# A change to a kernel

A Trainium2 kernel in raw Bass. Each change is traced through the code before it is run; then its result is given, and at the end why.

## The inputs

From the reference program:

~~~python
kernel_name = 'mk_vit_tower_cls_d1_tok_img768_r4_b27b77'
~~~

The reference program's inputs, by name, type and shape:

~~~text
x: float32 [64, 3, 224, 224]
cls_tok: float32 [1, 1, 192]
L0_tok_W_proj: float32 [192, 768]
L0_tok_b_proj: float32 [192]
L0_attn_wq: float32 [4, 192, 192]
L0_attn_wk: float32 [4, 192, 192]
L0_attn_wv: float32 [4, 192, 192]
L0_attn_wo: float32 [4, 192, 192]
L0_attn_w_gate: float32 [192, 768]
L0_attn_w_up: float32 [192, 768]
L0_ffn_gate_w: float32 [192, 4]
L0_ffn_gate_b: float32 [4]
L0_ffn_gate_center: float32 [4]
L0_ffn_w1: float32 [4, 192, 768]
L0_ffn_b1: float32 [4, 768]
L0_ffn_w2: float32 [4, 768, 192]
L0_ffn_b2: float32 [4, 192]
~~~

## The kernel

This version passes the check below. Parts that the changes do not touch are left out, as marked.

~~~python
from contextlib import ExitStack
import concourse.bass as bass
from concourse import mybir
F32 = mybir.dt.float32
F16 = mybir.dt.float16
U32 = mybir.dt.uint32
I32 = mybir.dt.int32
ALU = mybir.AluOpType
ACT = mybir.ActivationFunctionType
AX_X = mybir.AxisListType.X
IMGS = 64
PAIR = 2
STEPS = IMGS // PAIR
TOK = 197
TP = PAIR * TOK
D = 192
KB = 96
DB = D // KB
PATCH = 768
PKT = PATCH // 128
Z_BLOCKS = ((0, 128), (128, D - 128))
E = 4
HD = 16
G = E * D // KB
HG = KB // HD
HU = HG // 2
HP = HG // 2
QKP = E * D // 128
OB = E * D // 128
TERMS = ((0, 0), (1, 0), (1, 1), (2, 1), (3, 2), (4, 2), (4, 3), (5, 3))
KS, QS = 3, 2
VW = 2 * HD + 1
WIN = 64
# ... lines 34 to 47 stand in the diff
MASK_ID = 16384.0
LN_EPS = 1e-5
TOKENS = IMGS * TOK
# ... lines 51 to 54 left out
CAP = TOKENS + TS
# ... lines 56 to 60 left out
TPP = TP + 128 - ROWS[1]
W1N, W2N = 2 * 2 * HID, 2 * HM * D
WREC = W1N + W2N
def tile_of(tt):
# ... lines 65 to 71 stand in the diff
              masks, before, ids0, fill, table, out):
    rec_d = nc.dram_tensor("rec_d", (REC_ROWS, REC), F32, kind="Internal").ap()
    wx_d = nc.dram_tensor("wx_d", (E, 128, WREC), F16, kind="Internal").ap()
    bx_d = nc.dram_tensor("bx_d", (E, 2, D), F16, kind="Internal").ap()
    with ExitStack() as ctx:
        def sb(name, shape, dt=F32):
            return ctx.enter_context(nc.sbuf_tensor(name, shape, dt))
        attention = ExitStack()
        def sb1(name, shape, dt=F32):
            return attention.enter_context(nc.sbuf_tensor(name, shape, dt))
        def sem(name):
            return ctx.enter_context(nc.semaphore(name))
        ident_s = sb("ident_s", [128, 128])
# ... lines 85 to 89 left out
        wqkv_s = sb1("wqkv_s", [128, 2, 3, 2, E * D], F16)
        wgu_s = sb1("wgu_s", [128, 2, OB, 2 * D], F16)
        w1_s = sb1("w1_s", [128, 2, 2, E, HID], F16)
        w2_s = sb1("w2_s", [128, 2, E, HM, D], F16)
        gate_s = sb1("gate_s", [128, 2, 2, E], F16)
        b2_s = sb1("b2_s", [E, 2, D], F16)
        tok_bias_s = sb1("tok_bias_s", [128, 2, D])
# ... lines 97 to 103 stand in the diff
        z = sb1("z", [128, 4, D])
        rec = sb1("rec", [128, 4, REC])
        h, z2 = rec[:, :, 0:D], rec[:, :, D:IDC]
        rec_id = rec[:].bitcast(U32)[:, :, IDC]
        zt1 = sb1("zt1", [128, 3, TP], F16)
        zt2 = sb1("zt2", [128, 3, TPP], F16)
# ... lines 110 to 114 left out
        qt_f = sb1("qt_f", [128, 2 * QKP * TP], F16)
        kt_f = sb1("kt_f", [128, max(2 * QKP * TP, 2 * G * 2 * D)], F16)
        stacks_f = sb1("stacks_f", [128, (KS * HG + QS * HP) * TP], F16)
        v_f = sb1("v_f", [128, PAIR * 3 * E * 12 * VW], F16)
        qt = qt_f[:].rearrange("p (g s t) -> p g s t", s=2, g=QKP)
        kt = kt_f[:, 0:2 * QKP * TP].rearrange("p (g s t) -> p g s t", s=2, g=QKP)
        kst = stacks_f[:, 0:KS * HG * TP].rearrange("p (b h t) -> p b h t", b=KS, h=HG)
# ... lines 122 to 139 stand in the diff
        o_e = w2_s[:].rearrange("p s e m d -> p (s e m d)").bitcast(F32)[:, 0:2 * 4 * 2 * D].rearrange(
            "p (b t d) -> p b t d", b=2, t=4)
        lg = sb1("lg", [128, 4, E])
        top = sb1("top", [128, 4, 1])
        onehot = sb1("onehot", [128, 4, E], F16)
# ... lines 145 to 151 left out
        x_raw = sb1("x_raw", [128, PKT, TP])[:]
        bank = [ctx.enter_context(nc.psum_tensor(f"bank{n}", [128, 512], F32)) for n in range(8)]
        const_in = sem("const_in")
        stage_in = sem("stage_in")
        x_in = sem("x_in")
        y_out = sem("y_out")
        split_hi = sem("split_hi")
        split_lo = sem("split_lo")
        merge_mm = sem("merge_mm")
# ... lines 161 to 167 stand in the diff
        nums = sorted(s.num for s in S.values())
        assert nums == list(range(nums[0], nums[0] + len(nums)))
        per_turn = range(nums[0], nums[-1] + 1)
# ... lines 171 to 193 left out
        def product(psum, passes):
            for n, (stat, mov) in enumerate(passes):
                mm = nc.tensor.matmul(psum, stat, mov, start=(n == 0), stop=(n == len(passes) - 1))
            return mm
        PATCH_BANK, PATCH_PARTS = 7, 6
# ... lines 199 to 205 stand in the diff
            return bank[PROJ_BANK[n]][:, 0:2 * D if proj[n][0] == "v" else TP]
        def proj_target(n, part):
            kind, j = proj[n]
            if kind == "v":
                half, img, _, _ = tile_of(j // 2)
                return v[:, img, 2 * half, 24 * (j % 2):24 * (j % 2) + 24, part * HD:part * HD + HD]
            return (kt if kind == "k" else qt)[:, j, part, :]
# ... lines 213 to 217 left out
        def project_in(pe, n):
            kind, j = proj[n]
            if kind == "v":
                _, _, c0, _ = tile_of(j // 2)
# ... lines 222 to 228 left out
            product(proj_psum(n), passes).then_inc(S["proj_mm"], 1)
        def project_hi(act, n, first=0):
            act.wait_ge(S["proj_mm"], n - first + 1)
            nc.scalar.activation(proj_target(n, 0), proj_src(n), ACT.Copy, scale=proj_scale(n)
                                 ).then_inc(S["proj_hi"], 1)
        def project_lo(dve, n, first=0):
            dve.wait_ge(S["proj_hi"], n - first + 1)
            nc.vector.scalar_tensor_tensor(out=proj_target(n, 1), in0=proj_src(n), scalar=proj_scale(n),
                                           in1=proj_target(n, 0), op0=ALU.mult, op1=ALU.subtract
                                           ).then_inc(S["proj_lo"], 1)
        def stack_queries(sp, g, done):
            j0, p = place_of(g)
            for b in range(3):
                sp.dma_start(qst[32 * b:32 * b + 32, g % QS], qt[32 * p:32 * p + 32, j0:j0 + HP, (0, 0, 1)[b]]
                             ).then_inc(S[done], 16)
        def stack_keys(sp, g, done):
            j0, p = place_of(g)
            for b in range(3):
                for a in range(2):
                    r0, k0 = 32 * b + HD * a, 32 * p + HD * a
                    sp.dma_start(kst[r0:r0 + HD, g % KS, a:HG:2], kt[k0:k0 + HD, j0:j0 + HP, (0, 1, 0)[b]]
                                 ).then_inc(S[done], 16)
        def patch_part(pe, n):
            tt, part = divmod(n, PATCH_PARTS)
            _, _, c0, rows = tile_of(tt)
# ... lines 254 to 258 left out
            for p in range(size * part, size * part + size):
                mm = nc.tensor.matmul(patch_psum(tt), *passes[p], start=(p == 0), stop=(p == len(passes) - 1))
            if part == PATCH_PARTS - 1:
                mm.then_inc(S["patch_mm"], 1)
        def turn(pe, z, ready, b, blk, done):
            f0, fn = Z_BLOCKS[blk]
            for tt in range(4):
                _, _, c0, rows = tile_of(tt)
                if blk == 0:
                    pe.wait_ge(S[ready], tt + 1)
                mm = nc.tensor.transpose(bank[b][0:fn, c0:c0 + rows], z[0:rows, tt, f0:f0 + fn],
                                         ident_s[0:rows, 0:rows])
            mm.then_inc(S[done], 1)
        def high_of(act, b, blk, target, done, his):
            fn = Z_BLOCKS[blk][1]
            act.wait_ge(S[done], blk + 1)
            nc.scalar.copy(target[0:fn, 2 * blk, 0:TP], bank[b][0:fn, 0:TP]).then_inc(S[his], 1)
# ... lines 276 to 288 left out
        def moments(chain, src, tt):
            half, img, _, rows = tile_of(tt)
# ... lines 291 to 301 left out
        def normalise(dve, times, src, z, ready, tt):
            half, _, _, rows = tile_of(tt)
# ... lines 304 to 312 left out
        def logits(b):
            for tt in range(4):
                c0 = tile_of(tt)[2]
                mm = product(bank[b][:, E * tt:E * tt + E],
# ... lines 317 to 371 left out
        with nc.Block() as block:
            @block.sync
            def _(sp):
# ... lines 375 to 401 left out
            def _(act):
# ... lines 403 to 413 left out
            def _(dve):
                for n, (stage, c0, cols, rows, _, target, scale, _) in enumerate(splits):
                    dve.wait_ge(split_hi, n + 1)
                    nc.vector.scalar_tensor_tensor(out=target(1), in0=stage[0:rows, c0:c0 + cols],
                                                   scalar=scale, in1=target(0), op0=ALU.mult,
                                                   op1=ALU.subtract).then_inc(split_lo, 1)
                for g in range(OB):
                    dve.wait_ge(split_hi, len(splits) + g + 1)
                    nc.vector.scalar_tensor_tensor(out=wgu_s[:, 1, g, :], in0=bank[g][:, 0:2 * D],
                                                   scalar=WSCALE, in1=wgu_s[:, 0, g, :], op0=ALU.mult,
                                                   op1=ALU.subtract).then_inc(split_lo, 1)
                dve.wait_ge(split_hi, len(splits) + OB + 1)
                nc.vector.tensor_tensor(x_s[:, 1], x_raw, x_s[:, 0], ALU.subtract).then_inc(split_lo, 1)
# ... lines 427 to 432 left out
            def _(pe):
                pe.wait_ge(const_in, 16 * 2)
                for g in range(OB):
                    parts = [(m, e, k) for m, (b, e) in enumerate(TERMS) if b == g for k in range(DB)]
                    for n, (m, e, k) in enumerate(parts):
                        mm = nc.tensor.matmul(bank[g][:, 0:2 * D], wo_raw[:, k, m, :], wgu_raw[:, e * DB + k, :],
                                              start=(n == 0), stop=(n == len(parts) - 1))
                    mm.then_inc(merge_mm, 1)
        with nc.Block() as block:
            @block.sync
            def _(sp):
                sp.dma_start(x_raw, x_t[1]).then_inc(x_in, 16)
                sp.wait_ge(wx_out, 16 * (3 * E + 2))
                sp.wait_ge(S["dve_zeroed"], 1)
                sp.wait_ge(S["proj_lo"], 2 * HP)
                stack_queries(sp, 0, "stacked_next")
                stack_keys(sp, 0, "stacked_next")
                sp.wait_ge(S["stacked_next"], 16 * 9)
            @block.tensor
            def _(pe):
# ... lines 453 to 457 left out
                for n in range(NV, len(proj)):
                    before = [m for m in range(NV, n) if PROJ_BANK[m] == PROJ_BANK[n]]
                    if before:
                        pe.wait_ge(S["proj_lo"], before[-1] - NV + 1)
                    project_in(pe, n)
            @block.scalar
            def _(act):
# ... lines 465 to 468 left out
                act.wait_ge(x_in, 32)
# ... lines 470 to 472 left out
            def _(pool):
                inverse_std(pool, 0)
            @block.vector
            def _(dve):
                nc.vector.memset(stacks_f[:], 0.0).then_inc(S["dve_zeroed"], 1)
# ... lines 478 to 487 left out
                    low_of(dve, 4 + blk, blk, zt1, "z1t_hi", "z1t_lo")
                for n in range(NV, len(proj)):
                    project_lo(dve, n, NV)
# ... lines 491 to 500 stand in the diff
        SR, TR = 3, 3
        T_BANK, O_BANK, OT_BANK = SR, SR + TR, 7
        GU_BANKS = [u % SR for u in range(UNITS - SR, UNITS)] + [T_BANK] * (SR == 3)
# ... lines 504 to 520 stand in the diff
        Z2_MOMENTS, Z2_NORMS = {1: 0, 2: 1, 3: 2, 4: 3}, {6: (0, 1), 7: (2, 3)}
# ... lines 522 to 537 stand in the diff
            if 0 <= n < half:
                return range(n, n + PATCH_RATE)
            n -= PATCH_RATE * PATCH_GAP
            return range(n, n + PATCH_RATE) if half <= n < 2 * half else ()
        def ot_bank(e, blk):
            return bank[O_BANK if (e, blk) == (1, 1) else OT_BANK]
        with nc.Fori(0, STEPS, hint_back_edge=True) as i:
            with nc.Block(no_gpsimd_drain=True) as block:
                @block.sync
# ... lines 547 to 566 stand in the diff
                    stack_keys(sp, 0, "stacked_next")
                    sp.wait_ge(S["stacked_next"], 16 * 9)
# ... lines 569 to 635 stand in the diff
                        for tt in range(4):
                            _, _, c0, rows = tile_of(tt)
                            mm = nc.tensor.transpose(ot_bank(e, blk)[:, c0:c0 + rows],
                                                     o_e[0:rows, e, tt, 128 * blk:128 * blk + 128],
                                                     ident_s[0:rows, 0:rows])
                        mm.then_inc(S["ot_mm"], 1)
                    def gate_up(tt, b):
                        _, _, c0, rows = tile_of(tt)
                        for s, zi in ((0, 0), (0, 1), (1, 0)):
                            mm = nc.tensor.matmul(bank[GU_BANKS[tt]][0:rows, 0:2 * D], ot[:, b, zi, c0:c0 + rows],
# ... lines 646 to 648 left out
                    def gate_first(tt):
                        if tt == 0:
                            pe.wait_ge(S["ot_lo"], 3)
                        if tt < SR:
                            pe.wait_ge(S["p_ready"], UNITS - SR + tt + 1)
                        else:
                            pe.wait_ge(S["pt_lo"], UNITS)
                        for b in range(OB // 2):
                            gate_up(tt, b)
                    def project_next(n):
                        before = [m for m in range(NV, n) if PROJ_BANK[m] == PROJ_BANK[n]]
                        if n == NV:
                            pe.wait_ge(S["z1t_lo"], 2)
                        if before:
                            pe.wait_ge(S["proj_lo"], before[-1] + 1)
# ... lines 664 to 670 stand in the diff
                            scores(s)
                        for n in V_STEPS.get(s, ()):
                            before = [m for m in range(n) if PROJ_BANK[m] == PROJ_BANK[n]]
                            if before:
                                pe.wait_ge(S["proj_lo"], before[-1] + 1)
                            project_in(pe, n)
                        if s in Z2_TURNS:
                            if Z2_TURNS[s] == 0:
                                pe.wait_ge(S["proj_lo"], NV)
# ... lines 680 to 687 left out
                        for n in patch_at(s):
                            if n == 0:
                                pe.wait_ge(S["pos_read"], 1)
                                pe.wait_ge(S["x_lo"], 1)
# ... lines 692 to 721 left out
                    for tt in range(4):
                        for b in range(OB // 2, OB):
                            if tt == 0:
                                pe.wait_ge(S["ot_lo"], b + 1)
                            mm = gate_up(tt, b)
                        mm.then_inc(S["gu_mm"], 1)
# ... lines 728 to 732 left out
                def _(act):
                    def ot_high(e, blk):
                        act.wait_ge(S["ot_mm"], 3 * e + blk + 1)
                        nc.scalar.copy(ot[:, 3 * e + blk, 0, :], ot_bank(e, blk)[:, 0:TP]).then_inc(S["ot_hi"], 1)
                    def squash(tt):
                        rows = tile_of(tt)[3]
                        act.wait_ge(S["gu_mm"], tt + 1)
                        nc.scalar.activation(sig[0:rows, tt, :], bank[GU_BANKS[tt]][0:rows, 0:D], ACT.Tanh,
                                             scale=0.5 * INV).then_inc(S["sig_ready"], 1)
# ... lines 742 to 760 stand in the diff
                            ins.then_inc(S["p_ready"], 1)
                        for n in V_STEPS.get(s, ()):
                            project_hi(act, n)
                        if s - OT_HI in Z2_TURNS:
                            high_of(act, OT_BANK, Z2_TURNS[s - OT_HI], zt2, "z2t_mm", "z2t_hi")
                        if s - OT_HI in OT_STEPS:
# ... lines 767 to 769 left out
                    def cast_x(k):
                        if k == 0:
                            act.wait_ge(S["patch_mm"], 4)
                            act.wait_ge(x_in, 16 * i + 48)
                        nc.scalar.copy(x_s[:, 0, k], x_raw[:, k])
                    for g in range(G - 3, G):
                        act.wait_ge(S[f"stacked{g % 3}"], stacks_done(g))
# ... lines 777 to 790 left out
                def _(pool):
                    def divide(w):
# ... lines 793 to 796 left out
                        pool.wait_ge(S["o_copied"], w + 1)
                        nc.gpsimd.tensor_tensor(mine, o_raw[0:rows, w % 2, :, :, 0:HD],
                                                o_raw[0:rows, w % 2, :, :, HD:2 * HD],
                                                ALU.add).then_inc(S["o_summed"], 1)
                        pool.wait_ge(S["o_summed"], w + 1)
                        pool.wait_ge(S["o_rcp_ready"], w + 1)
# ... lines 803 to 815 stand in the diff
                @block.vector
                def _(dve):
# ... lines 818 to 824 stand in the diff
                    def invert_o(w):
                        rows = ROWS[w % 2]
                        dve.wait_ge(S["o_copied"], w + 1)
# ... lines 828 to 831 left out
                    def ot_low(e, blk):
                        dve.wait_ge(S["ot_hi"], 3 * e + blk + 1)
                        nc.vector.tensor_tensor(ot[:, 3 * e + blk, 1, :], ot_bank(e, blk)[:, 0:TP],
                                                ot[:, 3 * e + blk, 0, :], ALU.subtract).then_inc(S["ot_lo"], 1)
# ... lines 836 to 847 left out
                        nc.vector.tensor_tensor(h[0:rows, tt, :], h_in[0:rows, tt, :], gu, ALU.add)
                    for s in range(UNITS + LAG_LO):
                        w = window_at(s, LAG_OC)
# ... lines 851 to 879 stand in the diff
                        if s in Z2_MOMENTS:
                            moments(chain, h, Z2_MOMENTS[s])
                        for tt in Z2_NORMS.get(s, ()):
# ... lines 883 to 893 left out
                        done = [n for n in patch_at(s - PATCH_LAG) if (n + 1) % (2 * PATCH_PARTS) == 0]
# ... lines 895 to 924 left out
        with nc.Block() as block:
            @block.sync
            def _(sp):
                sp.wait_ge(wx_out, 16 * (3 * E + 2))
            @block.tensor
            def _(pe):
# ... lines 931 to 936 left out
            def _(act):
                act.wait_ge(x_in, 16 * (STEPS + 2))
# ... lines 939 to 941 left out
            def _(pool):
                inverse_std(pool, 0)
                scatter(pool)
                pool.wait_ge(scat, 64 * (STEPS + 1))
            @block.vector
            def _(dve):
# ... lines 948 to 1008 left out
        Z_BANK, H_BANK, HB, F_BANK = 0, 2, 3, 5
        def w1_of(j, s, blk, m):
            c0 = (2 * s + blk) * HID + 128 * m
            return wx_t[:, j % WS, c0:c0 + 128]
        def w2_of(j, s, m):
            c0 = W1N + (HM * s + m) * D
# ... lines 1015 to 1017 left out
        with nc.Block() as block:
            @block.sync
            def _(sp):
# ... lines 1021 to 1026 left out
                for j in range(NT):
                    r, w = j % RS, j % WS
                    row = sp.value_load(plan_i[0:1, j:j + 1], min_val=0, max_val=E * CAP)
# ... lines 1030 to 1043 left out
            def _(pe):
                def turn_tile(j):
# ... lines 1046 to 1048 left out
                    for blk in range(2):
                        for k in range(TK):
                            f0, fn = Z_BLOCKS[blk]
                            mm = nc.tensor.transpose(bank[Z_BANK + blk][0:fn, 128 * k:128 * k + 128],
# ... lines 1053 to 1085 left out
            def _(act):
# ... lines 1087 to 1105 left out
            def _(pool):
# ... lines 1107 to 1117 left out
            def _(dve):
                def zt_low(j):
                    dve.wait_ge(T["zt_hi"], 2 * j + 1)
                    nc.vector.tensor_tensor(zt_t[:, j % ZS, 1, :], bank[Z_BANK][:, 0:TS], zt_t[:, j % ZS, 0, :],
                                            ALU.subtract).then_inc(T["zt_lo"], 1)
                    dve.wait_ge(T["zt_hi"], 2 * j + 2)
                    nc.vector.tensor_tensor(zt_t[64:128, j % ZS, 2, :], bank[Z_BANK + 1][0:64, 0:TS],
                                            zt_t[0:64, j % ZS, 2, :], ALU.subtract).then_inc(T["zt_lo"], 1)
# ... lines 1126 to 1135 left out
                for j in range(NT):
                    for m in range(HM):
# ... lines 1138 to 1143 left out
                        nc.vector.tensor_tensor(ht[:, j % 2, 1, m, :], gel[:, a % GS, :], ht[:, j % 2, 0, m, :],
                                                ALU.subtract).then_inc(T["ht_lo"], 1)
# ... lines 1146 to 1150 left out
def layouts(x, cls_tok, L0_tok_W_proj, L0_tok_b_proj, L0_attn_wq, L0_attn_wk, L0_attn_wv, L0_attn_wo,
# ... lines 1152 to 1160 left out
    x_t = np.zeros((STEPS, 128, PKT, PAIR, TOK), f)
# ... lines 1162 to 1169 left out
    for g in range(G):
        j0, row = place_of(g)
        order[j0:j0 + HP, row] = HP * g + np.arange(HP)
    columns = (2 * HD * order.reshape(-1, 1) + np.arange(2 * HD)).reshape(-1)
    wq, wk, wv = (w.transpose(2, 0, 1).reshape(D, E * D) for w in (L0_attn_wq, L0_attn_wk, L0_attn_wv))
    wqkv = np.stack([packed(w) for w in (wq[:, columns], wk[:, columns], wv)], 1)
    wgu = np.concatenate([L0_attn_w_gate.T, L0_attn_w_up.T], 1)
    wo = np.zeros((D, 2 * E, 128), f)
    for m, (b, e) in enumerate(TERMS):
# ... lines 1179 to 1189 stand in the diff
    fill[:, REC:] = CAP * np.arange(E)
    c = np.ascontiguousarray
    return dict(
        x_t=x_t.reshape(STEPS, 128, PKT, TP),
# ... lines 1194 to 1206 left out
        masks=np.concatenate(masks, 1).astype(np.float16),
        before=np.stack([np.triu(np.ones((128, 128)), 1), np.ones((128, 128))], 1).astype(np.float16),
# ... lines 1209 to 1225 left out
~~~

## The check

Each version is built for the chip and then run in the instruction-level simulator with its race detector on. The run must end, and the outputs must be finite and agree with the reference within bounds. A version can fail by a data race, a semaphore race, a deadlock, NaN or inf, wrong values, a read of memory that it has not written, or a refusal by the build. The simulator fills memory that was never written with NaN and refuses most reads of bytes that still belong to an earlier tile.

## Change 1, to the kernel above

~~~diff
--- before.py
+++ after.py
@@ -34,14 +34,18 @@
 HID = 768
 HM = HID // 128
 ROWS = (128, TOK - 128)
-QW = (0, 128)
-EDGE = 4
-KW0 = (0, TOK - 128 - EDGE)
-KWN = (128, 128 + EDGE)
-EDGE_STEP = EDGE
-PTN = (HU * 128, HU * (TOK - 128) + EDGE)
-PT2 = (HU + 1) * (TOK - 128)
-UNITS = G * 8
+REST = TOK - 3 * WIN
+UQ = (0, 128 + REST, 128)
+UK = (0, TOK - 128, 129 - WIN)
+UKN = (128, 128, 128 + REST - UK[2])
+RM = 65
+UROWS = (128, 128, RM)
+UHEADS = (HU, HU, 1)
+LATE = WIN + REST
+RQ = HG * PAIR
+ZQ = 3 * WIN + REST + WIN
+PER = 7
+UNITS = G * PER
 WSCALE = 256.0
 INV = 1.0 / WSCALE
 MASKED = 61440.0
@@ -65,7 +69,8 @@
     half, img = tt // 2, tt % 2
     return half, img, TOK * img + 128 * half, ROWS[half]
 def unit_of(u):
-    return u // 8, u // 4 % 2, u // 2 % 2, u % 2
+    g, r = divmod(u, PER)
+    return g, 0 if r < 4 else 1 if r < 6 else 2, r // 2 % 2, r % 2
 def place_of(g):
     return HP * (g // 4), g % 4
 def vit_layer(nc, x_t, wp, tok_bias, wqkv, wo, wgu, gate_w, gate_bc, w1, b1, w2, b2, ident, mask_id,
@@ -97,7 +102,7 @@
         gate_bc_s = sb1("gate_bc_s", [128, 2, E])
         rank_s = sb1("rank_s", [128, E])
         mask_id_s = sb1("mask_id_s", [128, 128], F16)
-        masks_s = sb1("masks_s", [128, HU * sum(KWN)], F16)
+        masks_s = sb1("masks_s", [128, sum(h * n for h, n in zip(UHEADS, UKN))], F16)
         x_s = sb1("x_s", [128, 2, PKT, TP], F16)
         h_next = sb1("h_next", [128, 4, D])
         h_in = sb1("h_in", [128, 4, D])
@@ -122,18 +127,19 @@
         qst = stacks_f[:, KS * HG * TP:].rearrange("p (b h t) -> p b h t", b=QS, h=HP)
         v = v_f[:].rearrange("p (i n h c) -> p i n h c", i=PAIR, n=3, h=E * 12)
         XR, PR = 3, 4
-        OT_AT = PR * 2 * PT2 + XR * 256
-        p_s = sb1("p_s", [128, XR * HU * KWN[1]])
+        p_s = sb1("p_s", [128, XR * HU * 128])
         sig = p_s[:, 0:4 * D].rearrange("p (t d) -> p t d", t=4)
         smin = sb1("smin", [128, XR, HU])
-        pt_f = sb1("pt_f", [128, PR * 2 * HU * KWN[1]], F16)
+        pt_f = sb1("pt_f", [128, PR * 2 * HU * 128], F16)
         pt = pt_f[:].rearrange("p (r s n) -> p r s n", r=PR, s=2)
-        pt_late = w1_s[:].rearrange("p s b e n -> p (s b e n)")[:, 0:PR * 2 * PT2].rearrange(
-            "p (r s n) -> p r s n", r=PR, s=2)
-        edges = w1_s[:].rearrange("p s b e n -> p (s b e n)")[:, PR * 2 * PT2:PR * 2 * PT2 + XR * 256].bitcast(
-            F32).rearrange("p (r n) -> p r n", r=XR)
-        ot = w1_s[:].rearrange("p s b e n -> p (s b e n)")[:, OT_AT:OT_AT + 2 * OB * TP].rearrange(
-            "p (b c t) -> p b c t", b=OB, c=2)
+        freed = w1_s[:].rearrange("p s b e n -> p (s b e n)")
+        freed2 = w2_s[:].rearrange("p s e m d -> p (s e m d)")
+        PL_N, OT_N, QZ_N, RT_N = PR * 2 * HG * LATE, 2 * OB * TP, QS * HP * PAIR * ZQ, 2 * RQ * LATE
+        pt_late = freed[:, 0:PL_N].rearrange("p (r s h q) -> p r s h q", r=PR, s=2, h=HG)
+        ot = freed[:, PL_N:PL_N + OT_N].rearrange("p (b c t) -> p b c t", b=OB, c=2)
+        q_zeros = freed[:, PL_N + OT_N:PL_N + OT_N + QZ_N].rearrange("p (b h i n) -> p b h i n", b=QS, h=HP, i=PAIR)
+        OE_N = 2 * 2 * 4 * 2 * D
+        pt_rest = freed2[:, OE_N:OE_N + RT_N].rearrange("p (s h q) -> p s h q", s=2, h=RQ)
         gated = pt_f[:, 0:8 * D].bitcast(F32).rearrange("p (t d) -> p t d", t=4)
         o_raw = sb1("o_raw", [128, 2, PAIR, HG, VW])
         o_rcp = sb1("o_rcp", [128, 2, PAIR, HG, 1])
@@ -161,7 +167,7 @@
         scat = sem("scat")
         wx_out = sem("wx_out")
         names = """patch_mm embedded z1_ready z2_ready z1t_mm z1t_hi z1t_lo z2t_mm z2t_hi z2t_lo var_ready rstd_ready
-            dve_zeroed proj_mm proj_hi proj_lo v_dup stacked_next stacked0 stacked1 stacked2 scores_mm min_ready p_ready edge_ready pt_mm pt_hi pt_lo pv_mm
+            dve_zeroed proj_mm proj_hi proj_lo v_dup0 v_dup1 q_spread stacked_next stacked0 stacked1 stacked2 scores_mm min_ready p_ready pt_mm pt_hi pt_lo pv_mm
             o_copied o_summed o_rcp_ready o_ready ot_mm ot_hi ot_lo gu_mm sig_ready dve_own h_moved
             tail_ready lg_mm lg_read onehot_ready pos_mm pos_read pos_ready x_lo""".split()
         S = {n: sem(n) for n in names}
@@ -199,7 +205,7 @@
         def patch_psum(tt):
             return bank[PATCH_BANK][0:tile_of(tt)[3], D * (tt % 2):D * (tt % 2) + D]
         qk = [(kind, j) for j in range(QKP) for kind in ("k", "q")]
-        proj = [("v", j) for j in (0, 2, 1, 3, 4, 6, 5, 7)] + qk
+        proj = [("v", j) for j in (0, 2, 4, 6, 1, 3, 5, 7)] + qk
         NV = 8
         PROJ_BANK = [3, 4, 5, 6, 7, 6, 7, 7] + [4, 5, 4, 5, 4, 5, 6, 4, 5, 6, 4, 5]
         def proj_psum(n):
@@ -491,10 +497,10 @@
                 nc.vector.memset(zt2[:], 0.0)
                 nc.vector.memset(rec[:], 0.0)
                 nc.vector.memset(early[:], FAR)
-                nc.vector.memset(v[:, :, 1], 0.0)
                 dve.wait_ge(wx_out, 16 * (3 * E + 2))
                 nc.vector.memset(pt_late, 0.0)
-                nc.vector.memset(edges, 0.0)
+                nc.vector.memset(q_zeros, 0.0)
+                nc.vector.memset(pt_rest, 0.0)
         nc.all_engine_barrier(sems_to_clear=per_turn)
         def stacks_done(g):
             return 16 * sum(9 if m > 0 else 0 for m in range(g % 3, g + 1, 3))
@@ -504,17 +510,24 @@
         def o_bank(rows):
             return bank[O_BANK][0:rows, 0:PAIR * HG * VW].rearrange("p (i h c) -> p i h c", i=PAIR, h=HG)
         def p_slot(u):
-            c0 = u % XR * HU * KWN[1]
-            return p_s[0:ROWS[unit_of(u)[1]], c0:c0 + HU * KWN[unit_of(u)[1]]]
+            kind = unit_of(u)[1]
+            c0 = u % XR * HU * 128
+            return p_s[0:UROWS[kind], c0:c0 + UHEADS[kind] * UKN[kind]]
+        def turned_probs(u):
+            kind, t = unit_of(u)[1], bank[T_BANK + u % TR]
+            if kind == 0:
+                return t[:, 0:HU * 128]
+            if kind == 1:
+                return t[:, 0:HG * WIN].rearrange("p (h q) -> p h q", h=HG)
+            return t[0:UKN[2], 0:RQ * REST].rearrange("p (h q) -> p h q", h=RQ)
         def probs(u, hl):
-            return pt_late[:, u % PR, hl] if unit_of(u)[1] else pt[:, u % PR, hl, 0:PTN[0]]
-        def turned_probs(u):
-            return bank[T_BANK + u % TR][:, 0:PTN[unit_of(u)[1]]]
-        def edge_of(u):
-            return u // 8 * 4 + u % 4
-        def split_heads(ap):
-            return ap.rearrange("p (h k) -> p h k", h=HU)
-        LAG_EDGE, LAG_T, LAG_HI, LAG_LO, LAG_PV = 1, 2, 3, 4, 5
+            kind = unit_of(u)[1]
+            if kind == 0:
+                return pt[:, u % PR, hl]
+            return pt_late[:, u % PR, hl, :, REST:LATE] if kind == 1 else pt_rest[0:UKN[2], hl, :, 0:REST]
+        def split_heads(ap, kind):
+            return ap.rearrange("p (h k) -> p h k", h=UHEADS[kind])
+        LAG_T, LAG_HI, LAG_LO, LAG_PV = 2, 3, 4, 5
         LAG_OC, LAG_OR = 6, 7
         LAG_V = 1
         V_STEPS = {0: (0, 1), 1: (2, 3), 2: (4,), 3: (5,), 4: (6,), 6: (7,)}
@@ -522,16 +535,18 @@
         Z2_TURNS = {9: 0, 12: 1}
         AT_LOGITS, AT_WEIGH, AT_CHOOSE, AT_COUNT, AT_PLACE, AT_RANK = 15, 16, 17, 19, 20, 21
         PATCH_STEP, PATCH_GAP, PATCH_LAG, PATCH_RATE = 22, 2, 1, 2
-        OT_STEPS = {41: 0, 44: 1, 47: 2}
+        OT_STEPS = {38: 0, 41: 1, 44: 2}
         OT_HI, OT_LO = 1, 2
-        Z1_MOMENTS, Z1_NORMS, Z1_TURNS = {40: 0, 42: 1, 44: 2, 46: 3}, {49: (0, 1), 50: (2, 3)}, {52: 0, 56: 1}
-        GU_STEPS = {65: 0}
+        Z1_MOMENTS, Z1_NORMS, Z1_TURNS = {37: 0, 39: 1, 41: 2, 43: 3}, {46: (0, 1), 47: (2, 3)}, {48: 0, 52: 1}
+        GU_STEPS = {57: 0}
         GATE_PROJ = (range(NV + 3, NV + 4), range(NV + 4, NV + 6), range(NV + 6, NV + 7), range(NV + 7, NV + 8))
         GATE_CAST = (range(0, 1), range(1, 3), range(3, 4), range(4, 6))
         PIPE = UNITS + LAG_PV
         def window_at(s, lag):
             u = s - lag
-            return u // 4 if 0 <= u < UNITS and u % 4 == 3 else None
+            return {3: 2 * (u // PER), 6: 2 * (u // PER) + 1}.get(u % PER) if 0 <= u < UNITS else None
+        def window_end(w):
+            return PER * (w // 2) + (PER if w % 2 else 4)
         def patch_at(s):
             half = 2 * PATCH_PARTS
             n = PATCH_RATE * (s - PATCH_STEP)
@@ -547,20 +562,26 @@
                 def _(sp):
                     stack_queries(sp, 1, "stacked1")
                     stack_keys(sp, 1, "stacked1")
+                    def copy_values(part):
+                        heads, done = slice(24 * part, 24 * part + 24), S[f"v_dup{part}"]
+                        k0, n0 = UK[2], 128 - UK[2]
+                        sp.dma_start(v[0:n0, :, 1, heads], v[k0:128, :, 0, heads]).then_inc(done, 16)
+                        sp.dma_start(v[n0:UKN[2], :, 1, heads], v[128 - UK[1]:128 - UK[1] + REST, :, 2, heads]
+                                     ).then_inc(done, 16)
                     sp.wait_ge(S["proj_lo"], 4)
-                    for j in range(HU):
-                        for img in range(PAIR):
-                            sp.dma_start(v[EDGE_STEP * j:EDGE_STEP * j + EDGE, img, 1, j::HU],
-                                         v[KW0[1]:KW0[1] + EDGE, img, 0, j::HU]).then_inc(S["v_dup"], 16)
+                    copy_values(0)
                     stack_keys(sp, 2, "stacked2")
-                    sp.wait_ge(S["x_lo"], 1)
-                    sp.dma_start(x_raw, x_t[(i + 2) % STEPS]).then_inc(x_in, 16)
+                    sp.wait_ge(S["proj_lo"], NV)
+                    copy_values(1)
                     for g in range(2, G):
-                        sp.wait_ge(S["scores_mm"], 8 * (g - QS + 1))
+                        sp.wait_ge(S["scores_mm"], PER * (g - QS + 1))
                         stack_queries(sp, g, f"stacked{g % 3}")
                         if g + 1 < G:
-                            sp.wait_ge(S["scores_mm"], 8 * (g + 1 - KS + 1))
+                            sp.wait_ge(S["scores_mm"], PER * (g + 1 - KS + 1))
                             stack_keys(sp, g + 1, f"stacked{(g + 1) % 3}")
+                        if g == 3:
+                            sp.wait_ge(S["x_lo"], 1)
+                            sp.dma_start(x_raw, x_t[(i + 2) % STEPS]).then_inc(x_in, 16)
                     sp.wait_ge(S["proj_lo"], NV + 2 * HP)
                     sp.wait_ge(S["scores_mm"], UNITS)
                     stack_queries(sp, 0, "stacked_next")
@@ -569,67 +590,85 @@
                 @block.tensor
                 def _(pe):
                     def scores(u):
-                        g, half, hh, img = unit_of(u)
-                        q0, rows = TOK * img + QW[half], ROWS[half]
-                        k0, kn = TOK * img + KW0[half], KWN[half]
-                        if u % 8 == 0 and g > 0:
+                        g, kind, hh, img = unit_of(u)
+                        rows, n = UROWS[kind], UHEADS[kind] * UKN[kind]
+                        if u % PER == 0 and g > 0:
                             pe.wait_ge(S[f"stacked{g % 3}"], stacks_done(g))
+                        if u % PER == 4:
+                            pe.wait_ge(S["q_spread"], 2 * g + 2)
                         if u >= SR:
                             pe.wait_ge(S["p_ready"], u - SR + 1)
-                        ps = bank[u % SR][0:rows, 0:HU * kn]
-                        m0 = half * HU * KWN[0]
-                        nc.tensor.matmul(ps, mask_id_s[:, 0:rows], masks_s[:, m0:m0 + HU * kn],
-                                         start=True, stop=False)
-                        for two, j0, j1 in ((0, 0, 2), (1, 2, 3)) if hh == 0 else ((1, 0, 1), (2, 1, 3)):
-                            h0 = HU * hh
-                            mm = nc.tensor.matmul(ps[:, j0 * kn:j1 * kn], qst[:, g % QS, two, q0:q0 + rows],
-                                                  kst[:, g % KS, h0 + j0:h0 + j1, k0:k0 + kn],
-                                                  start=False, stop=(j1 == HU))
+                        ps = bank[u % SR][0:rows, 0:n]
+                        m0 = sum(UHEADS[k] * UKN[k] for k in range(kind))
+                        nc.tensor.matmul(ps, mask_id_s[:, 0:rows], masks_s[:, m0:m0 + n], start=True, stop=False)
+                        if kind == 2:
+                            for c in range(RQ):
+                                h, img = divmod(c, PAIR)
+                                k0, z0 = TOK * img + UK[2], 3 * WIN - REST * c
+                                mm = nc.tensor.matmul(ps, q_zeros[:, g % QS, h // 2, img, z0:z0 + RM],
+                                                      kst[:, g % KS, h, k0:k0 + UKN[2]],
+                                                      start=False, stop=(c == RQ - 1))
+                        else:
+                            q0, k0 = TOK * img + UQ[kind], TOK * img + UK[kind]
+                            for half in ((hh,), (0, 1))[kind]:
+                                for two, j0, j1 in ((0, 0, 2), (1, 2, 3)) if half == 0 else ((1, 0, 1), (2, 1, 3)):
+                                    h0 = HU * half
+                                    queries = (qst[:, g % QS, two, q0:q0 + 128] if kind == 0 else
+                                               q_zeros[:, g % QS, two, img, (1 - half) * WIN:(1 - half) * WIN + 128])
+                                    mm = nc.tensor.matmul(ps[:, j0 * 128:j1 * 128], queries,
+                                                          kst[:, g % KS, h0 + j0:h0 + j1, k0:k0 + 128],
+                                                          start=False, stop=(j1 == HU and half == (hh, 1)[kind]))
                         mm.then_inc(S["scores_mm"], 1)
                     def turn_p(u):
-                        _, half, _, _ = unit_of(u)
-                        rows, kn = ROWS[half], KWN[half]
+                        kind = unit_of(u)[1]
+                        rows, kn = UROWS[kind], UKN[kind]
                         turned = bank[T_BANK + u % TR]
                         pe.wait_ge(S["p_ready"], u + 1)
                         if u >= TR:
                             pe.wait_ge(S["pt_lo"], u - TR + 1)
                         else:
                             pe.wait_ge(S["proj_lo"], PROJ_BANK.index(T_BANK + u) + 1)
-                        if half:
-                            pe.wait_ge(S["edge_ready"], edge_of(u) + 1)
-                            nc.tensor.transpose(turned[:, HU * rows:HU * rows + rows], edges[0:rows, u % XR],
-                                                ident_s[0:rows, 0:rows])
-                        for j in range(HU):
-                            k0 = j * kn + kn - 128
-                            mm = nc.tensor.transpose(turned[:, j * rows:j * rows + rows],
-                                                     p_slot(u)[:, k0:k0 + 128], ident_s[0:rows, 0:rows])
+                        for j in range(UHEADS[kind]):
+                            mm = nc.tensor.transpose(turned[0:kn, j * rows:j * rows + rows],
+                                                     p_slot(u)[:, j * kn:j * kn + kn], ident_s[0:rows, 0:rows])
                         mm.then_inc(S["pt_mm"], 1)
                     def times_v(u):
-                        g, half, hh, img = unit_of(u)
-                        w = u // 4
-                        rows = ROWS[half]
+                        g, kind, hh, img = unit_of(u)
                         pe.wait_ge(S["pt_lo"], u + 1)
                         if u == 0:
                             pe.wait_ge(S["proj_lo"], 6)
                         if u == UNITS // 2:
                             pe.wait_ge(S["proj_lo"], NV)
-                        if u == 4:
-                            pe.wait_ge(S["v_dup"], 16 * PAIR * HU)
-                        if u % 4 == 0 and w >= 1:
-                            pe.wait_ge(S["o_copied"], w)
-                        h0 = HG * g + HU * hh
-                        o = o_bank(rows)[:, img, HU * hh:HU * hh + HU, :]
-                        if half:
-                            nc.tensor.matmul(o, probs(u, 0)[:, HU * rows:PT2], v[:, img, 1, h0:h0 + HU, :],
-                                             start=True, stop=False)
-                        for j in range(HU):
-                            for hl in range(2):
-                                mm = nc.tensor.matmul(o[:, j], probs(u, hl)[:, j * rows:j * rows + rows],
-                                                      v[:, img, 2 * half, h0 + j, :],
-                                                      start=(hl == 0 and not half), stop=(hl == 1 and not half))
-                        if half:
-                            mm = nc.tensor.matmul(o, probs(u, 1)[:, HU * rows:PT2], v[:, img, 1, h0:h0 + HU, :],
-                                                  start=False, stop=True)
+                        if kind == 2:
+                            pe.wait_ge(S[f"v_dup{g // 4}"], 32)
+                        if u % PER in (0, 4):
+                            w = 2 * g + (u % PER == 4)
+                            if w >= 1:
+                                pe.wait_ge(S["o_copied"], w)
+                        if kind == 0:
+                            o = o_bank(128)[:, img]
+                            for j in range(HU):
+                                h = HU * hh + j
+                                for hl in range(2):
+                                    mm = nc.tensor.matmul(o[:, h], probs(u, hl)[:, j * 128:j * 128 + 128],
+                                                          v[:, img, 0, HG * g + h, :], start=(hl == 0), stop=(hl == 1))
+                        elif kind == 1:
+                            o = o_bank(LATE)[:, img]
+                            for m in range(HG):
+                                h = HU * (m % 2) + m // 2
+                                for hl in range(2):
+                                    mm = nc.tensor.matmul(o[:, h], pt_late[:, u % PR, hl, m], v[:, img, 2, HG * g + h, :],
+                                                          start=(img == m == hl == 0), stop=False,
+                                                          skip_group_check=True)
+                        else:
+                            for c in range(RQ):
+                                h, img = divmod(c, PAIR)
+                                o = o_bank(LATE)[:, img]
+                                for hl in range(2):
+                                    mm = nc.tensor.matmul(o[:, h], pt_rest[0:UKN[2], hl, c],
+                                                          v[0:UKN[2], img, 1, HG * g + h, :], start=False,
+                                                          stop=(c == RQ - 1 and hl == 1),
+                                                          skip_group_check=True)
                         mm.then_inc(S["pv_mm"], 1)
                     def turn_o(e, blk):
                         pe.wait_ge(S["o_ready"], G * e + G)
@@ -664,7 +703,7 @@
                         elif PROJ_BANK[n] == O_BANK:
                             pe.wait_ge(S["ot_lo"], 5)
                         else:
-                            pe.wait_ge(S["pt_lo"], UNITS - (T_BANK + TR - 1 - PROJ_BANK[n]) - 1)
+                            pe.wait_ge(S["pt_lo"], 1 + max(u for u in range(UNITS) if T_BANK + u % TR == PROJ_BANK[n]))
                         project_in(pe, n)
                     for s in range(PIPE):
                         if s < UNITS:
@@ -742,19 +781,17 @@
                     for s in range(UNITS + LAG_HI):
                         u = s - LAG_HI
                         if 0 <= u < UNITS:
-                            half = unit_of(u)[1]
                             act.wait_ge(S["pt_mm"], u + 1)
                             if u >= PR:
                                 act.wait_ge(S["pv_mm"], u - PR + 1)
-                            nc.scalar.copy(probs(u, 0)[:, 0:PTN[half]], turned_probs(u)
-                                           ).then_inc(S["pt_hi"], 1)
+                            nc.scalar.copy(probs(u, 0), turned_probs(u)).then_inc(S["pt_hi"], 1)
                         if s < UNITS:
-                            half = unit_of(s)[1]
-                            rows, kn = ROWS[half], KWN[half]
+                            kind = unit_of(s)[1]
+                            rows, kn = UROWS[kind], UKN[kind]
                             act.wait_ge(S["min_ready"], s + 1)
                             if s >= XR:
                                 act.wait_ge(S["pt_mm"], s - XR + 1)
-                            for j in range(HU):
+                            for j in range(UHEADS[kind]):
                                 ins = nc.scalar.activation(
                                     p_slot(s)[:, j * kn:j * kn + kn], bank[s % SR][0:rows, j * kn:j * kn + kn],
                                     ACT.Exp, scale=-1.0, bias=smin[0:rows, s % XR, j:j + 1])
@@ -803,13 +840,27 @@
                         rcp = o_rcp[0:rows, w % 2]
                         nc.gpsimd.tensor_tensor(mine, mine, rcp.broadcast_to([rows, PAIR, HG, HD]),
                                                 ALU.mult).then_inc(S["o_ready"], 1)
-                    nc.gpsimd.tensor_tensor(x_s[:, 1], x_raw, x_s[:, 0], ALU.subtract).then_inc(S["x_lo"], 1)
+                    def spread_queries(g):
+                        q = qst[0:96, g % QS].rearrange("p h (i t) -> p h i t", i=PAIR)
+                        if g > 0:
+                            pool.wait_ge(S[f"stacked{g % 3}"], stacks_done(g))
+                        if g >= QS:
+                            pool.wait_ge(S["scores_mm"], PER * (g - QS + 1))
+                        nc.gpsimd.tensor_copy(q_zeros[0:96, g % QS, :, :, WIN:2 * WIN], q[:, :, :, UQ[1]:TOK]
+                                              ).then_inc(S["q_spread"], 1)
+                        nc.gpsimd.tensor_copy(q_zeros[0:96, g % QS, :, :, 3 * WIN:3 * WIN + REST],
+                                              q[:, :, :, UQ[2]:UQ[2] + REST]).then_inc(S["q_spread"], 1)
+                    spread_queries(0)
                     inverse_std(pool, 0)
                     nc.gpsimd.tensor_copy(h_in[:, 0:2], h_next[:, 0:2])
                     nc.gpsimd.tensor_copy(h_in[0:ROWS[1], 2:4], h_next[0:ROWS[1], 2:4]).then_inc(S["h_moved"], 1)
+                    spread_queries(1)
+                    nc.gpsimd.tensor_tensor(x_s[:, 1], x_raw, x_s[:, 0], ALU.subtract).then_inc(S["x_lo"], 1)
                     for w in range(2 * G):
                         divide(w)
-                        if w == 2:
+                        if w % 2 == 1 and w // 2 + 2 < G:
+                            spread_queries(w // 2 + 2)
+                        if w == 3:
                             scatter(pool)
                         if w == 9:
                             inverse_std(pool, 1)
@@ -818,7 +869,7 @@
                     chain = Chain(dve)
                     def take_o(w):
                         rows = ROWS[w % 2]
-                        dve.wait_ge(S["pv_mm"], 4 * w + 4)
+                        dve.wait_ge(S["pv_mm"], window_end(w))
                         if w >= 2:
                             dve.wait_ge(S["o_ready"], w - 1)
                         nc.vector.tensor_copy(o_raw[0:rows, w % 2], o_bank(rows)).then_inc(S["o_copied"], 1)
@@ -851,29 +902,19 @@
                         if w is not None:
                             take_o(w)
                         if s < UNITS:
-                            half = unit_of(s)[1]
-                            rows, kn = ROWS[half], KWN[half]
-                            ps = split_heads(bank[s % SR][0:rows, 0:HU * kn])
-                            least = smin[0:rows, s % XR, :]
+                            kind = unit_of(s)[1]
+                            rows, n = UROWS[kind], UHEADS[kind] * UKN[kind]
+                            ps = split_heads(bank[s % SR][0:rows, 0:n], kind)
+                            least = smin[0:rows, s % XR, 0:UHEADS[kind]]
                             dve.wait_ge(S["scores_mm"], s + 1)
                             nc.vector.tensor_reduce(least, ps, AX_X, ALU.min).then_inc(S["min_ready"], 1)
                         for n in V_STEPS.get(s - LAG_V, ()):
                             project_lo(dve, n)
                         u = s - LAG_LO
                         if 0 <= u < UNITS:
-                            half = unit_of(u)[1]
                             dve.wait_ge(S["pt_hi"], u + 1)
-                            nc.vector.tensor_tensor(probs(u, 1)[:, 0:PTN[half]], turned_probs(u),
-                                                    probs(u, 0)[:, 0:PTN[half]], ALU.subtract
+                            nc.vector.tensor_tensor(probs(u, 1), turned_probs(u), probs(u, 0), ALU.subtract
                                                     ).then_inc(S["pt_lo"], 1)
-                        u = s - LAG_EDGE
-                        if 0 <= u < UNITS and unit_of(u)[1]:
-                            dve.wait_ge(S["p_ready"], u + 1)
-                            if u >= XR:
-                                dve.wait_ge(S["pt_mm"], u - XR + 1)
-                            nc.vector.tensor_copy(edges[0:EDGE, u % XR, 0:HU * EDGE],
-                                                  split_heads(p_slot(u)[0:EDGE])[:, :, 0:EDGE]
-                                                  ).then_inc(S["edge_ready"], 1)
                         w = window_at(s, LAG_OR)
                         if w is not None:
                             invert_o(w)
@@ -1179,11 +1220,13 @@
         i0, i1 = max(128 * b, D * e), min(128 * b + 128, D * e + D)
         wo[:, m, i0 - 128 * b:i1 - 128 * b] = L0_attn_wo[e][:, i0 - D * e:i1 - D * e]
     masks = []
-    for half in range(2):
-        q = QW[half] + np.arange(128)[:, None]
-        k = KW0[half] + np.arange(KWN[half])[None, :]
+    row = np.arange(128)[:, None]
+    for q, k0, kn, heads in ((row, UK[0], UKN[0], HU), (UQ[1] + row % WIN, UK[1], UKN[1], HU),
+                             (UQ[2] + row % REST, UK[2], UKN[2], 1)):
+        k = k0 + np.arange(kn)[None, :]
         m = np.where((q - k >= 0) & (q - k < WIN), 0.0, MASKED)
-        masks.append(np.tile(m, (1, HU)))
+        masks.append(np.tile(m, (1, heads)))
+    masks[2][RQ * REST:] = 0.0
     ids0 = np.stack([tile_of(tt)[2] + np.arange(128) for tt in range(4)], 1) - TP
     fill = np.zeros((128, REC + E), f)
     fill[:, IDC] = np.array([FAR_ID], np.uint32).view(f)[0]
~~~

### Trace

1. Hunks in order.
 - Constants: three unit kinds, PER=7, UNITS=56.
 - `unit_of`, and the `masks_s` width.
 - `p_s`, `pt_f`; `pt_late`, `ot` and `q_zeros` alias `w1_s`; `pt_rest` aliases `w2_s`.
 - Semaphores: `v_dup` and `edge_ready` go, `v_dup0`, `v_dup1` and `q_spread` come.
 - V projection order; memsets; accessors; step tables.
 - SP: `copy_values`, and the `x_raw` reload moves.
 - PE: `scores`, `turn_p`, `times_v`, the `project_next` wait.
 - ACT and DVE: shapes by kind, edge copy removed.
 - Pool: `spread_queries`, later `x_lo`, scatter at w=3.
 - Host masks.

2. Numbers: HG=6, HU=HP=3, G=8, REST=5, UQ=(0,133,128), UK=(0,69,65), UKN=(128,128,68), LATE=69, RQ=12, ZQ=261. Kind 1 covers queries 133..196 over keys 69..196, where q=133 needs k≥70. Kind 2 covers queries 128..132 over keys 65..132, where q=128 needs k≥65. Windows are complete.

3. Does the aliasing fit? PL_N=3312, OT_N=4728 and QZ_N=3132 sum to 11172, against 2·2·4·768=12288 in `w1_s`. OE_N=6144 equals the 3072 fp32 of `o_e`, and adding RT_N=1656 gives 7800 of 9216 in `w2_s`. No overlap. The memsets follow `dve.wait_ge(wx_out, 16 * (3 * E + 2))`, and a barrier follows them. Masks grow 112 bytes while `p_s` and `pt_f` shrink by 336, so space falls.

4. Zero-padded queries. `spread_queries` fills columns 64..127 and 192..196. Kind 1, half 0 reads 64..191, putting queries in rows 0..63; half 1 reads 0..127, putting them in rows 64..127. Kind 2 reads from z0=192−5c for 65 columns: c=0 gives 192..256, within 261, and c=11 gives 137..201, clear of 127, with queries at rows 55..59. Rows 60..64 have zero queries and `masks[2][RQ * REST:] = 0.0`, so exp yields 1, finite. Partitions 96..127 keep the memset zeros.

5. Head mapping. Kind 1 transposes give columns j·128+half·64+q, so m=2j+half, and `h = HU * (m % 2) + m // 2` inverts that. Kind 2 columns are 5c+q with c=2h+img, the same `divmod(c, PAIR)` in both places. Pair h//2 holds head h, consistent with kind 0's pairs. Mask offsets are 0, 384 and 768, total 836, matching the host widths.

6. Is `q_zeros` ordered? Write of g waits `scores_mm` ≥ 7(g−1), so every unit of g−2 has finished with the slot. The read waits `q_spread` ≥ 2g+2 at unit 7g+4; kind 2 at 7g+6 follows on the same PE queue. For g=0 the `qst` data was completed by `stacked_next` in the previous turn; g≥1 waits its `stacked` count of 144 per stack.

7. Could SP overwrite `qst` while Pool reads it? `stack_queries(g)` waits 7(g−1) scores. Those include unit 7(g−2)+4, which waited for both spreads of g−2. For g=2, seven scores imply `q_spread` 2. The order is transitive and holds.

8. Values. New V order: first four projections are heads 0..23 of all tiles, so `proj_lo` 4 permits `copy_values(0)`, and 8 permits part 1. Block 1 rows 0..62 take tokens 65..127. The source of rows 63..67 is block 2 rows 59..63. The old kernel paired block 2 with key slice `kn - 128`, that is token 69 onward, hence tokens 128..132. All 68 rows read are written, so the dropped `v[:, :, 1]` memset is not missed. Each part's two DMAs make 32, the full wait; g//4 picks the part with heads 6g. The projection operand lines are left out.

9. PSUM accumulation of the late window. The first kind 1 matmul, img=m=hl=0, starts and clears the bank's bits on quadrants 0..2, as the Trainium skill's PSUM page states. The remaining columns then overwrite at hl=0 and add at hl=1. Unit 5 (img 1) finds clear bits. Kind 2 adds with start=False. `pt_late` columns 0..4 are zero, leaving rows 0..4 at zero; `pt_rest` columns 5..68 are zero. Every element of the 69 rows is written. Kind 0 starts each head, but each head's pair of matmuls is consecutive, so cleared bits of finished heads do no harm.

10. Rings. `pt_rest` has one slot: unit 13's copy waits `pv_mm` 10, past unit 6. `pt_late` and `pt` reuse at distance four under the same wait. Transposes wait `pt_lo` u−2, and `p_s` waits `pt_mm` s−2. Edge waits left together with their only consumer in `turn_p`.

11. Windows. `window_end` gives 4, 7, 11, ..., 56. PE units 0 and 4 of a group wait `o_copied` 2g and 2g+1. At PE step 9, unit 4 wants `take_o(0)`, DVE step 9, which needs `pv_mm` 4 from PE step 8. At step 12, unit 7 wants `take_o(1)`, needing `pv_mm` 7 from step 11. No cycle there. Window 14 copies at 58 and inverts at 59, inside 60 steps; window 15 falls after the loop as its predecessor did, in lines left out.

12. Can Pool stall the pipe? `spread_queries(0)` comes first, so scores 4 proceeds. `spread_queries(1)` follows moments at DVE steps 1..4, needed at 11. `spread_queries(2)` follows divide(1), ready around step 13, needed at 18. Scatter after divide(3) blocks only later windows: `take_o(5)` at step 26 needs divide(3), `o_ready` 4; spread 4 is needed at unit 32. The wait lines of scatter are left out. At w=9 the spread of g=6 needs 35 scores, then the variance at step 43, before norms at 46. Spread 7 follows divide(11), steps 47 to 48, needed at 53.

13. SP: waits `proj_lo` 8 (PE step 6) before group 2 stacking; group 2 starts at unit 14. The `x_raw` reload waits `x_lo`, which Pool posts early and which patches need at step 22. The reload still precedes the late cast and its `x_in` wait. No knot forms.

14. Bank handover. GU_BANKS become [2,0,1,3]; tile 0 waits `p_ready` 54, unit 53 on bank 2. `project_next` waits 56 for bank 4 (unit 55) and 54 for bank 5 (unit 53). Patches end at step 35, embedding at DVE 36, moments start at 37, OT at 38. The waits that guard bank 7 around OT and Z1 are partly in left-out lines; the new order of steps keeps the old sequence. Z1 norms at 47 precede the second half of turn waits at 48 without circularity.

15. Operands: Pool touches SBUF only, every new compute operand starts at partition 0, and the widths of the changed matmuls stay at or below 384 columns. DVE subtractions take one PSUM input each.

16. Weighing: no fault followed through. The riskiest new access is Pool reading `qst` while SP refills it; `pe.wait_ge(S["q_spread"], 2 * g + 2)` before the counted scores closes it. Residual doubt lies in left-out bank 7 waits. The forecast is that the version passes.

Verdict before the run: it passes the check (chance of passing: 86 in 100).

### Result

The version passed the check. It also gave the right result on a Trainium2 chip.

## Why change 1 passed

A near version produced NaN or inf:

~~~text
NonfiniteError: o_rcp has 11264 nonfinite elements, 85.02415458937197%
~~~

From that version to this one:

~~~diff
--- before.py
+++ after.py
@@ -659,5 +659,6 @@
                                 for hl in range(2):
                                     mm = nc.tensor.matmul(o[:, h], pt_late[:, u % PR, hl, m], v[:, img, 2, HG * g + h, :],
-                                                          start=(hl == 0), stop=(hl == 1))
+                                                          start=(img == m == hl == 0), stop=False,
+                                                          skip_group_check=True)
                         else:
                             for c in range(RQ):
@@ -666,5 +667,6 @@
                                 for hl in range(2):
                                     mm = nc.tensor.matmul(o[:, h], pt_rest[0:UKN[2], hl, c],
-                                                          v[0:UKN[2], img, 1, HG * g + h, :], start=False, stop=(hl == 1),
+                                                          v[0:UKN[2], img, 1, HG * g + h, :], start=False,
+                                                          stop=(c == RQ - 1 and hl == 1),
                                                           skip_group_check=True)
                         mm.then_inc(S["pv_mm"], 1)
~~~

The weakest place is the accumulation of the late window in one PSUM bank. There `pt_rest` products with `start=False` must add onto sums that units of kind 1 left.

The deciding rule is in the Trainium skill's PSUM page: a starting matmul clears the written-bits of the whole bank on every quadrant it touches, and a later matmul without start overwrites where the bit is clear. `start=(img == m == hl == 0)` starts once, so all 12 head columns keep their bits.

The near version started at every `hl == 0`. Each head wiped its predecessors' bits, and only the last column (img 1, m=5, head 5) stayed marked. The first kind 2 matmul on each other column overwrote the kind 1 sum. In rows 5..68 `pt_rest` is zero, so the denominators became zero and their reciprocals nonfinite.

The message fits: 64 rows times 11 columns is 704, and 69 times 12 is 828, which is 85.024%. Times HD=16 this gives 11264 of 13248, likely counted at Pool's read of `rcp.broadcast_to([rows, PAIR, HG, HD])`. The changed `stop` values do not explain it: the page gives the last-matmul flag no effect on hardware.

The trace in hindsight. The forecast was right. Step 9 decided it: one start clears quadrants 0..2, later columns overwrite once and then add, and kind 2 adds. Step 16 nevertheless named the `qst` read as the riskiest access; the near run shows that the start flag was a real place to break.

Step 13 is loose: `stack_keys(sp, 2, "stacked2")` stands before the wait for `proj_lo` 8, and only the queries of group 2 are stacked after it.

Step 14 leaned on left-out bank 7 waits, step 12 on left-out scatter waits, step 11 on the left-out tail after the loop, and step 8 on left-out projection operands. The pass settles these for the checker's run, and the chip gave the right result too.

To carry over. When a change lets several matmul groups share a PSUM bank and a later unit adds to all of them, check that no start flag falls between a column's first partial sum and its last addition, since a start clears the bits of every column in the bank on its quadrants.
